# A change to a kernel

A Trainium2 kernel in Tile for eight cores. Each change is traced through the code before it is run; then its result is given, and at the end why.

## The reference

~~~python
import numpy as np
import jax
import jax.numpy as jnp
def _softmax(x, axis=-1):
    return jax.nn.softmax(x, axis=axis)
def _gelu(x):
    return jax.nn.gelu(x, approximate=True)
def _silu(x):
    return jax.nn.silu(x)
def _sigmoid(x):
    return jax.nn.sigmoid(x)
def _layernorm(x, axis=-1, eps=1e-05):
    m = jnp.mean(x, axis=axis, keepdims=True)
    v = jnp.var(x, axis=axis, keepdims=True)
    return (x - m) / jnp.sqrt(v + eps)
def _scatter_add(tgt, idx, src, axis=0):
    return tgt.at[idx].add(src)
def _segment_sum(src, seg, n):
    return jax.ops.segment_sum(src, seg, n)
kernel_name = 'mk_adaln_d1_jaxref_r4_bde05e'
def setup_float32(seed: int=0):
    np.random.seed(seed)
    _w = jnp.asarray
    def _L0_attn_setup():
        import jax, jax.numpy as jnp
        import numpy as np
        ROPE_THETA = 10000.0
        def _apply_rope(x, theta=ROPE_THETA):
            L, d_k = (x.shape[-2], x.shape[-1])
            inv_freq = 1.0 / theta ** (jnp.arange(0, d_k, 2, dtype=jnp.float32) / d_k)
            ang = jnp.arange(L, dtype=jnp.float32)[:, None] * inv_freq[None, :]
            ang = jnp.repeat(ang, 2, axis=-1)
            xr = x.reshape(x.shape[:-1] + (d_k // 2, 2))
            rot = jnp.stack((-xr[..., 1], xr[..., 0]), axis=-1).reshape(x.shape)
            return x * jnp.cos(ang) + rot * jnp.sin(ang)
        key = jax.random.key(0)
        k1, k2, k3 = jax.random.split(key, 3)
        B, L, D = (2, 512, 512)
        std_qkv = np.sqrt(2.0 / (D + 3 * D)).astype(np.float32)
        std_o = np.sqrt(2.0 / (D + D)).astype(np.float32)
        return {'x': jax.random.normal(k1, (B, L, D), dtype=jnp.float32), 'W_qkv': jax.random.normal(k2, (3 * D, D), dtype=jnp.float32) * std_qkv, 'W_o': jax.random.normal(k3, (D, D), dtype=jnp.float32) * std_o}
    _L0_attn_in = _L0_attn_setup()
    def _L0_ffn_setup():
        import jax, jax.numpy as jnp
        import numpy as np
        TOP_K = 2
        key = jax.random.key(0)
        k0, k1, k2, k3 = jax.random.split(key, 4)
        B, S, D, E, H = (4, 256, 512, 16, 256)
        x = jax.random.normal(k0, (B, S, D), jnp.float32) * 0.02
        Wg = jax.random.normal(k1, (E, D), jnp.float32) * 0.02
        balance_bias = jnp.zeros((E,), jnp.float32)
        W1 = jax.random.normal(k2, (E, D, H), jnp.float32) * 0.02
        W2 = jax.random.normal(k3, (E, H, D), jnp.float32) * 0.02
        return {'x': x, 'Wg': Wg, 'balance_bias': balance_bias, 'W1': W1, 'W2': W2}
    _L0_ffn_in = _L0_ffn_setup()
    _L0_c = _w((lambda *s: np.random.randn(*s).astype(np.float32) * 0.05)(4, 512))
    _L0_wmod = _w((lambda *s: np.random.randn(*s).astype(np.float32) * 0.05)(512, 6 * 512) * 512 ** (-0.5))
    _d = {'L0_attn_x': _L0_attn_in['x'], 'L0_attn_W_qkv': _L0_attn_in['W_qkv'], 'L0_attn_W_o': _L0_attn_in['W_o'], 'L0_ffn_Wg': _L0_ffn_in['Wg'], 'L0_ffn_balance_bias': _L0_ffn_in['balance_bias'], 'L0_ffn_W1': _L0_ffn_in['W1'], 'L0_ffn_W2': _L0_ffn_in['W2'], 'L0_c': _L0_c, 'L0_wmod': _L0_wmod}
    _x0 = _d['L0_attn_x']
    _d['L0_attn_x'] = jax.random.normal(jax.random.fold_in(jax.random.key(0), 1), (4, 1024, 512), dtype=_x0.dtype)
    del _x0
    return _d
def reference_float32(L0_attn_x, L0_attn_W_qkv, L0_attn_W_o, L0_ffn_Wg, L0_ffn_balance_bias, L0_ffn_W1, L0_ffn_W2, L0_c, L0_wmod):
    def _L0_attn_ref(x, W_qkv, W_o):
        import jax, jax.numpy as jnp
        import numpy as np
        ROPE_THETA = 10000.0
        def _apply_rope(x, theta=ROPE_THETA):
            L, d_k = (x.shape[-2], x.shape[-1])
            inv_freq = 1.0 / theta ** (jnp.arange(0, d_k, 2, dtype=jnp.float32) / d_k)
            ang = jnp.arange(L, dtype=jnp.float32)[:, None] * inv_freq[None, :]
            ang = jnp.repeat(ang, 2, axis=-1)
            xr = x.reshape(x.shape[:-1] + (d_k // 2, 2))
            rot = jnp.stack((-xr[..., 1], xr[..., 0]), axis=-1).reshape(x.shape)
            return x * jnp.cos(ang) + rot * jnp.sin(ang)
        B, L, D = x.shape
        H = 16
        dh = D // H
        qkv = jnp.einsum('bld,ed->ble', x, W_qkv)
        q, k, v = jnp.split(qkv, 3, axis=-1)
        q = q.reshape(B, L, H, dh).transpose(0, 2, 1, 3)
        k = k.reshape(B, L, H, dh).transpose(0, 2, 1, 3)
        v = v.reshape(B, L, H, dh).transpose(0, 2, 1, 3)
        q = _apply_rope(q)
        k = _apply_rope(k)
        scale = 1.0 / np.sqrt(dh).astype(np.float32)
        att = jnp.einsum('bhqd,bhkd->bhqk', q, k) * scale
        causal = jnp.tril(jnp.ones((L, L), dtype=bool))
        att = jnp.where(causal, att, -jnp.inf)
        p = jax.nn.softmax(att, axis=-1)
        y = jnp.einsum('bhqk,bhkd->bhqd', p, v)
        y = y.transpose(0, 2, 1, 3).reshape(B, L, D)
        return jnp.einsum('bld,ed->ble', y, W_o)
    def _L0_ffn_ref(x, Wg, balance_bias, W1, W2):
        import jax, jax.numpy as jnp
        import numpy as np
        TOP_K = 2
        B, S, D = x.shape
        E = Wg.shape[0]
        xf = x.reshape(-1, D)
        T = xf.shape[0]
        gate_logits = xf @ Wg.T
        gate_scores = jax.nn.sigmoid(gate_logits + balance_bias)
        topk_scores, topk_idx = jax.lax.top_k(gate_scores, TOP_K)
        topk_scores = topk_scores / (topk_scores.sum(-1, keepdims=True) + 1e-06)
        combine = jnp.zeros((T, E), xf.dtype).at[jnp.arange(T)[:, None], topk_idx].add(topk_scores)
        h = jax.nn.silu(jnp.einsum('td,edh->teh', xf, W1))
        out = jnp.einsum('teh,te,ehd->td', h, combine, W2)
        return out.reshape(B, S, D)
    x = L0_attn_x
    mod = (_silu(L0_c) @ L0_wmod).reshape(L0_c.shape[0], 6, 1, -1)
    sa, ca, ga, sb, cb, gb = (mod[:, 0], mod[:, 1], mod[:, 2], mod[:, 3], mod[:, 4], mod[:, 5])
    ga = (2 * (ga >= 0) - 1) * jnp.maximum(jnp.abs(ga), 0.25)
    gb = (2 * (gb >= 0) - 1) * jnp.maximum(jnp.abs(gb), 0.25)
    h = _layernorm(x, axis=-1) * (1 + ca) + sa
    x = x + ga * _L0_attn_ref(h, L0_attn_W_qkv, L0_attn_W_o)
    h = _layernorm(x, axis=-1) * (1 + cb) + sb
    x = x + gb * _L0_ffn_ref(h, L0_ffn_Wg, L0_ffn_balance_bias, L0_ffn_W1, L0_ffn_W2)
    return x
_drawn_inputs = setup_float32
def setup_float32(seed=0):
    import zlib
    import numpy as np
    out = dict(_drawn_inputs(seed))
    spreads = {'L0_ffn_balance_bias': (0.0, 0.8)}
    factors = {'L0_attn_W_qkv': 3.076,
     'L0_attn_W_o': 2.773,
     'L0_ffn_Wg': 4.448,
     'L0_ffn_W1': 4.239,
     'L0_ffn_W2': 4.152}
    for name, (base, spread) in spreads.items():
        noise = np.random.default_rng([zlib.crc32(name.encode()), seed]).standard_normal(out[name].shape)
        drawn = base * np.exp(spread * noise) if base else spread * noise
        out[name] = jnp.asarray(drawn.astype(out[name].dtype))
    for name, factor in factors.items():
        out[name] = (out[name] * factor).astype(out[name].dtype)
    return out
def setup_inputs():
    return {k: jnp.asarray(v).astype(jnp.bfloat16) for k, v in setup_float32(0).items()}
def reference(**inputs):
    out = reference_float32(**{k: v.astype(jnp.float32) for k, v in inputs.items()})
    return jax.tree.map(lambda v: v.astype(jnp.bfloat16), out)
~~~

## The kernel

This version passes the check below.

~~~python
import numpy as np
import ml_dtypes
from concourse import bass, mybir
from concourse.libnrt import PhysicalAddress
from concourse.replica_groups import get_dma_mask_from_physical, logical_to_physical_core_id
BF = mybir.dt.bfloat16
F16 = mybir.dt.float16
F32 = mybir.dt.float32
ALU = mybir.AluOpType
ACT = mybir.ActivationFunctionType
SHIFT = 30.0
NEG = -1.0e30
CAP = 384
RB = 96
SCALE = float(1.0 / np.sqrt(32.0))
def input_shard_spec():
    b = ("core_a", "core_b")
    return {"L0_attn_x": (b, None, None), "L0_c": (b, None)}
def _consts():
    bf = ml_dtypes.bfloat16
    d = np.arange(128) % 32
    inv = 1.0 / 10000.0 ** ((d // 2 * 2).astype(np.float64) / 32.0)
    ang = inv[:, None] * np.arange(1024)[None, :]
    sgn = np.where(d % 2 == 0, -1.0, 1.0)[:, None]
    trig = np.stack([np.cos(ang), np.sin(ang) * sgn], 1)
    ident = np.eye(128)
    tri = np.where(np.arange(128)[None, :] > np.arange(128)[:, None], NEG, 0.0)
    before = (np.arange(128)[:, None] < np.arange(128)[None, :]).astype(np.float32)
    iota = np.concatenate([np.arange(16), np.arange(16) * CAP, 48 - np.arange(48)])[None, :] * np.ones((128, 1))
    hm = (np.arange(128)[:, None] // 32 == np.arange(4)[None, :]).astype(np.float32)
    vis = np.zeros((2, 128, 2), np.float32)
    for h in range(2):
        vis[h, :, 0] = -SHIFT + (0.0 if h == 1 else NEG)
        vis[h, :, 1] = -SHIFT + (0.0 if h == 0 else NEG)
    return dict(
        trig=trig.astype(np.float16), cb=np.concatenate([ident, tri, before, tri.T], 1).astype(bf),
        id16=ident.astype(np.float16), hm=hm.astype(np.float32), vis=vis,
        idf=ident.astype(np.float32), iota=iota.astype(np.float32),
    )
def kernel(tc, ins, outs):
    nc = tc.nc
    x_d, c_d = ins["L0_attn_x"], ins["L0_c"]
    wqkv_d, wo_d = ins["L0_attn_W_qkv"], ins["L0_attn_W_o"]
    wg_d, bb_d = ins["L0_ffn_Wg"], ins["L0_ffn_balance_bias"]
    w1_d, w2_d, wmod_d = ins["L0_ffn_W1"], ins["L0_ffn_W2"], ins["L0_wmod"]
    out_d = outs[0]
    K = {k: nc.inline_tensor(v, name="k_" + k) for k, v in _consts().items()}
    from contextlib import ExitStack
    with ExitStack() as st:
        cp = st.enter_context(tc.sbuf_pool(name="const", bufs=1))
        wk = st.enter_context(tc.sbuf_pool(name="work", bufs=2))
        ps = st.enter_context(tc.psum_pool(name="ps", bufs=1))
        ep_cm = tc.sbuf_pool(name="early", bufs=1)
        ep = ep_cm.__enter__()
        pid = nc.sync.partition_id()
        h = nc.sync.snap(pid % 2)
        hA = nc.sync.snap(h * 128)
        hB = nc.sync.snap(128 - h * 128)
        mhalf = cp.tile([128, 1], F32, name="mhalf")
        nc.gpsimd.memset(mhalf[:], -0.5)
        cb = cp.tile([128, 512], BF, name="cb")
        ident, trineg, before, negkq = cb[:, 0:128], cb[:, 128:256], cb[:, 256:384], cb[:, 384:512]
        id16 = cp.tile([128, 128], F16, name="id16")
        crow = cp.tile([4, 128], BF, name="crow")
        nc.sync.dma_start(crow[:], c_d[:, :].rearrange("o (k p) -> (o k) p", p=128))
        wmod = [ep.tile([128, 4, 1024], BF, name=f"wmod{i}", tag="wmod", bufs=2) for i in range(2)]
        wm_v = wmod_d[:, :].rearrange("(k p) n -> p k n", p=128)
        nc.sync.dma_start(wmod[0][:], wm_v[:, :, 0:1024])
        nc.sync.dma_start(cb[:], K["cb"][:, :])
        nc.sync.dma_start(id16[:], K["id16"][:, :])
        xs, trig = [], []
        def own(p):
            return bass.ds(p * 256 + (hA if p % 2 == 0 else hB), 128)
        def load_x(p):
            t = cp.tile([128, 512], BF, name=f"x{p}")
            nc.sync.dma_start(t[:], x_d[0, own(p), :])
            xs.append(t)
        def load_trig(p):
            t = ep.tile([128, 2, 128], F16, name=f"trig{p}")
            nc.sync.dma_start(t[:], K["trig"][:, :, own(p)])
            trig.append(t)
        load_x(0)
        load_x(1)
        wqn = ep.tile([128, 12, 512], BF, name="wqn")
        wq_v = wqkv_d[:, :].rearrange("(t p) d -> p t d", p=128)
        nc.sync.dma_start(wqn[:, 4:8, :], wq_v[:, 4:8, :])
        load_trig(0)
        for i in (2, 0):
            nc.sync.dma_start(wqn[:, 4 * i : 4 * i + 4, :], wq_v[:, 4 * i : 4 * i + 4, :])
        load_x(2)
        load_x(3)
        hm = cp.tile([128, 4], F32, name="hm")
        nc.sync.dma_start(hm[:], K["hm"][:, :])
        vis = cp.tile([128, 2], F32, name="vis")
        nc.sync.dma_start(vis[:], K["vis"][bass.ds(h, 1), :, :].rearrange("o p t -> (o p) t"))
        for p in range(1, 4):
            load_trig(p)
        won = ep.tile([128, 4, 512], BF, name="won")
        nc.sync.dma_start(won[:], wo_d[:, :].rearrange("(t p) d -> p t d", p=128))
        nc.sync.dma_start(wmod[1][:], wm_v[:, :, 1024:2048])
        def load_late():
            wmod.append(ep.tile([128, 4, 1024], BF, name="wmod2", tag="wqn"))
            xz = xs_d[:, :].rearrange("(z p n) (h d) -> z p (n h) d", z=12, p=128, h=2)
            loads = [(wmod[2][:], wm_v[:, :, 2048:3072])]
            for e in range(0, 16, 2):
                loads.append((w1[:, e : e + 2], w1_d[e : e + 2].rearrange("e (k p) h -> p e k h", p=128)))
                loads.append((w2[:, e : e + 2], w2_d[e : e + 2].rearrange("e (m p) d -> p e m d", p=128)))
            for z in range(12):
                loads.append((xz[z], zz[:, 0:256].unsqueeze(1).broadcast_to([128, 8, 256])))
            done = []
            for dst, src in loads:
                d = nc.sync.dma_start(dst, src)
                if len(done) >= 2:
                    tc.add_manual_dep(d.ins, done[-2].ins.name, mybir.DependencyInfo(mybir.DependencyClass.Sync, mybir.DependencyReason.DATA),
                                      reason="two loads in flight")
                done.append(d)
        wgn = cp.tile([16, 512], BF, name="wgn")
        nc.sync.dma_start(wgn[:], wg_d[:, :])
        bias16 = cp.tile([128, 16], BF, name="bias16")
        nc.sync.dma_start(bias16[:], bb_d[:].rearrange("(o e) -> o e", o=1).broadcast_to([128, 16]))
        idf = cp.tile([128, 128], F32, name="idf")
        nc.sync.dma_start(idf[:], K["idf"][:, :])
        iota = cp.tile([128, 80], F32, name="iota")
        nc.sync.dma_start(iota[:], K["iota"][:, :])
        w1 = cp.tile([128, 16, 4, 256], BF, name="w1")
        w2 = cp.tile([128, 16, 2, 512], BF, name="w2")
        xs_d = nc.dram_tensor("xs_rows", [16 * CAP, 512], BF)
        ys_d = nc.dram_tensor("ys_rows", [16 * CAP, 512], BF)
        comb_d = nc.dram_tensor("comb_rows", [16, 128], BF)
        zz = cp.tile([128, 264], BF, name="zz")
        nc.gpsimd.memset(zz[:], 0.0)
        def gps(shape, dt=F32):
            return ps.tile(shape, dt, name="g", tag="g", bufs=2)
        warm = ps.tile([128, 264], F32, name="warm", tag="acc", bufs=1)
        for _ in range(20):
            nc.tensor.matmul(warm[:], lhsT=zz[:, 0:128], rhs=zz[:], start=True, stop=True)
        pc = gps([128, 4], BF)
        nc.tensor.transpose(pc[:, 0:4], crow[:], ident[0:4, 0:4])
        cT = wk.tile([128, 4], F32, name="cT")
        nc.vector.tensor_copy(cT[:], pc[:, 0:4])
        th0 = wk.tile([128, 4], F32, name="th0")
        nc.scalar.activation(th0[:], cT[:], ACT.Tanh, scale=0.5)
        nc.vector.tensor_scalar(th0[:], th0[:], 1.0, 0.5, ALU.add, ALU.mult)
        sc = cp.tile([128, 4], BF, name="sc")
        nc.vector.tensor_mul(sc[:], th0[:], cT[:])
        scb = cp.tile([128, 4, 128], BF, name="scb")
        for k in range(4):
            nc.vector.tensor_copy(scb[:, k, :], sc[:, k : k + 1].broadcast_to([128, 128]))
        def mod_cols(j, name, add1):
            pm = gps([128, 4])
            for t in range(4):
                for k in range(4):
                    nc.tensor.matmul(
                        pm[:, t : t + 1], lhsT=wmod[j // 2][:, k, j % 2 * 512 + t * 128 : j % 2 * 512 + (t + 1) * 128],
                        rhs=sc[:, k : k + 1], start=(k == 0), stop=(k == 3))
            o = cp.tile([128, 4], F32, name=name)
            nc.vector.tensor_scalar_add(o[:], pm[:], 1.0 if add1 else 0.0)
            return o
        def mod_rows(j, name, add=None):
            pm = gps([128, 512])
            for k in range(4):
                nc.tensor.matmul(pm[:], lhsT=scb[:, k, :], rhs=wmod[j // 2][:, k, j % 2 * 512 : j % 2 * 512 + 512],
                                 start=(k == 0), stop=(k == 3))
            if add is not None:
                o = cp.tile([128, 512], F32, name=name)
                nc.scalar.activation(o[:], pm[:], ACT.Copy, bias=add)
                return o
            s = ep.tile([128, 512], F32, name="gs", tag="gs")
            a = ep.tile([128, 512], F32, name="gabs", tag="gabs")
            nc.vector.tensor_scalar(s[:], pm[:], 0.0, 2.0, ALU.is_ge, ALU.mult)
            nc.vector.tensor_scalar(a[:], pm[:], -1.0, 0.25, ALU.mult, ALU.max)
            nc.vector.tensor_tensor(a[:], a[:], pm[:], ALU.max)
            o = cp.tile([128, 512], F32, name=name)
            nc.vector.scalar_tensor_tensor(o[:], s[:], -1.0, a[:], ALU.add, ALU.mult)
            return o
        wT = ep.tile([128, 4, 1536], BF, name="wT")
        def transpose_w(src, dst, t0, eng=None):
            pt = ps.tile([128, 4, 2, 128], BF, name="pw", tag="S", bufs=2)
            for u in range(2):
                for k in range(4):
                    nc.tensor.transpose(pt[:, k, u, :], src[:, t0 + u, k * 128 : (k + 1) * 128], ident)
            cpy = nc.scalar.copy if eng is None else nc.vector.tensor_copy
            cpy(dst[:, :, t0 * 128 : (t0 + 2) * 128], pt[:].rearrange("p k u e -> p k (u e)"))
        transpose_w(wqn, wT, 4)
        transpose_w(wqn, wT, 6, nc.vector)
        sa = mod_cols(0, "sa", False)
        ca = mod_cols(1, "ca", True)
        def ln_stats(x_ap, nm):
            s6 = wk.tile([128, 6], F32, name="s6" + nm)
            nc.vector.bn_stats(s6[:], x_ap)
            mv = wk.tile([128, 2], F32, name="mv" + nm)
            nc.vector.bn_aggr(mv[:], s6[:])
            rs = wk.tile([128, 1], F32, name="rs" + nm)
            ve = wk.tile([128, 1], F32, name="ve" + nm)
            nc.vector.tensor_scalar_add(ve[:], mv[:, 1:2], 1e-5)
            nc.gpsimd.tensor_tensor(rs[:], ve[:], mhalf[:], ALU.pow)
            return mv, rs
        hT = [None] * 4
        st1 = [ln_stats(xs[p][:], f"a{p}") for p in range(4)]
        def ln1(p):
            hT[p] = ep.tile([128, 4, 128], F16, name="hT", bufs=3)
            mv, rs = st1[p]
            xh = ep.tile([128, 512], F16, name="xh", bufs=3)
            nc.vector.tensor_scalar(xh[:], xs[p][:], mv[:, 0:1], rs[:], ALU.subtract, ALU.mult)
            pt = ps.tile([128, 4, 128], F16, name="px", tag="Y", bufs=1)
            for k in range(4):
                nc.tensor.transpose(pt[:, k, :], xh[:, k * 128 : (k + 1) * 128], id16[:])
            for k in range(4):
                if p < 2 and k % 2:
                    nc.scalar.activation(hT[p][:, k, :], pt[:, k, :], ACT.Identity, bias=sa[:, k : k + 1], scale=ca[:, k : k + 1])
                else:
                    nc.vector.tensor_scalar(hT[p][:, k, :], pt[:, k, :],
                                            ca[:, k : k + 1], sa[:, k : k + 1], ALU.mult, ALU.add)
        kv = [[cp.tile([128, 1040], F16, name=f"kv{p}{w}") for w in range(2)] for p in range(4)]
        kT = [[t[:, 0:512].rearrange("p (c k) -> p c k", c=4) for t in kv[p]] for p in range(4)]
        vv = [[t[:, 512:1040].bitcast(BF).rearrange("p (h d) -> p h d", h=16) for t in kv[p]] for p in range(4)]
        qm = [None] * 4
        for p in range(4):
            nc.gpsimd.memset(vv[p][0][:, :, 32:33], 1.0)
        swap = [i ^ 1 for i in range(32)]
        def qkv(p):
            def rope(g, dst):
                raw = ep.tile([128, 4, 128], F16, name="raw", bufs=3)
                pk = gps([128, 4, 128])
                for ct in range(4):
                    for k in range(4):
                        nc.tensor.matmul(pk[:, ct, :], lhsT=wT[:, k, (g * 4 + ct) * 128 : (g * 4 + ct + 1) * 128],
                                         rhs=hT[p][:, k, :], start=(k == 0), stop=(k == 3))
                nc.scalar.copy(raw[:], pk[:])
                cs = trig[p][:, 0, :].unsqueeze(1).broadcast_to([128, 4, 128])
                sn = trig[p][:, 1, :].unsqueeze(1).broadcast_to([128, 4, 128])
                sh = ep.tile([128, 4, 128], F16, name="sh", bufs=2)
                nc.vector.stream_shuffle(sh[:].rearrange("p a b -> p (a b)"), raw[:].rearrange("p a b -> p (a b)"), swap)
                t1 = ep.tile([128, 4, 128], F16, name="rt", bufs=2)
                nc.gpsimd.tensor_mul(t1[:], raw[:], cs)
                nc.vector.tensor_mul(sh[:], sh[:], sn)
                nc.vector.tensor_add(dst, t1[:], sh[:])
            rope(1, kT[p][0])
            if p == 0:
                transpose_w(wqn, wT, 8)
                transpose_w(wqn, wT, 10, nc.vector)
            pv = ps.tile([128, 512], F32, name="pv", tag="acc", bufs=1)
            for k in range(4):
                nc.tensor.matmul(pv[:], lhsT=hT[p][:, k, :], rhs=wT[:, k, 1024:1536], start=(k == 0), stop=(k == 3))
            (nc.scalar.copy if p < 2 else nc.vector.tensor_copy)(vv[p][0][:, :, 0:32], pv[:].rearrange("p (h d) -> p h d", d=32))
            share(p)
            if p == 0:
                ln1(1)
                transpose_w(wqn, wT, 0)
                transpose_w(wqn, wT, 2, nc.vector)
            qT = ep.tile([128, 4, 128], F16, name="qT", bufs=1)
            rope(0, qT[:])
            qm[p] = cp.tile([128, 4, 4, 128], F16, name=f"qm{p}")
            for j in range(4):
                if p < 2 and j % 2:
                    nc.scalar.activation(qm[p][:, :, j, :], qT[:], ACT.Copy, scale=hm[:, j : j + 1])
                else:
                    nc.vector.tensor_scalar_mul(qm[p][:, :, j, :], qT[:], hm[:, j : j + 1])
        kv_out = [kv[p][1][:] for p in range(4)]
        cs_ = ExitStack()
        sib = cs_.enter_context(tc.collective(replica_groups=[list(range(8))], shared_outs=kv_out, sems=4, alternate_barrier_sems=True))
        def share(p):
            for arm in tc.SwitchCoreId([mybir.EngineType.Pool], n=128):
                me, peer = (logical_to_physical_core_id(q) for q in (arm.logical, arm.logical ^ 1))
                mask, pa = get_dma_mask_from_physical(me, peer), PhysicalAddress.from_phys(peer)
                sib.remote_dma(kv_out[p], kv[p][0][:], remote_sem=sib.sems[p], pid=pa.pnc, routing_id=pa.rid, dma_engine_mask=mask)
                assert bin(get_dma_mask_from_physical(peer, me)).count("1") == 16
            sib.wait_inc(sib.sems[p], 16, acquire=[kv_out[p]])
        nshift = cp.tile([128, 1], F32, name="nshift")
        nc.gpsimd.memset(nshift[:], -SHIFT)
        okc = cp.tile([128, 8], F32, name="okc")
        ys = [cp.tile([128, 16, 32], BF, name=f"y{p}") for p in range(4)]
        def attn(p):
            y = ys[p]
            for hf in range(2):
                Y = ps.tile([128, 8, 33], F32, name="Y", tag="Y", bufs=1)
                nc.tensor.matmul(Y[:].rearrange("p a b -> p (a b)"), lhsT=zz[:, 0:128], rhs=zz[:], start=True, stop=False,
                                 skip_group_check=True)
                for cc in range(2):
                    ct = hf * 2 + cc
                    for kp in range(p + 1):
                        S = ps.tile([128, 2, 512], F32, name="S", tag="S", bufs=2)
                        for w in range(2):
                            nc.tensor.matmul(S[:, w, :], lhsT=kT[kp][w][:, ct, :],
                                             rhs=qm[p][:, ct, :, :].rearrange("p a b -> p (a b)"), start=True,
                                             stop=not (p == 3 and kp == 3 and w == 0))
                            if p == 3 and kp == 3 and w == 0:
                                nc.tensor.matmul(S[:, w, :], lhsT=ident, rhs=negkq.unsqueeze(1).broadcast_to([128, 4, 128]),
                                                 start=False, stop=True)
                        P = wk.tile([128, 2, 4, 128], BF, name="P", bufs=3)
                        if kp < p:
                            nc.scalar.activation(P[:].rearrange("p w a b -> p (w a b)"), S[:].rearrange("p w n -> p (w n)"),
                                                 ACT.Exp, bias=nshift[:], scale=SCALE)
                        else:
                            nc.scalar.activation(P[:, 0].rearrange("p a b -> p (a b)"), S[:, 0, :],
                                                 ACT.Exp, bias=nshift[:], scale=SCALE)
                            nc.scalar.activation(P[:, 1].rearrange("p a b -> p (a b)"), S[:, 1, :],
                                                 ACT.Exp, bias=vis[:, p % 2 : p % 2 + 1], scale=SCALE)
                            if p < 3:
                              nc.gpsimd.affine_select(P[:, 0], P[:, 0], pattern=[[0, 4], [1, 128]],
                                                    compare_op=ALU.is_ge, fill=0.0, base=0, channel_multiplier=-1)
                        for j in range(4):
                            for w in range(2):
                                nc.tensor.matmul(Y[:, cc * 4 + j, :], lhsT=P[:, w, j, :], rhs=vv[kp][w][:, ct * 4 + j, :],
                                                 start=False, stop=(kp == p and w == 1), skip_group_check=True)
                        yield
                l8 = wk.tile([128, 8], F32, name="l8")
                nc.vector.tensor_copy(l8[:], Y[:, :, 32])
                t8 = wk.tile([128, 8], F32, name="t8")
                nc.vector.tensor_single_scalar(t8[:], l8[:], 1e-31, ALU.is_ge)
                nc.vector.scalar_tensor_tensor(t8[:], l8[:], 1e34, t8[:], ALU.is_le, ALU.mult,
                                               accum_out=okc[:, 2 * p + hf : 2 * p + hf + 1])
                rl = wk.tile([128, 8, 1], F32, name="rl")
                nc.vector.reciprocal(rl[:, :, 0], l8[:])
                nc.vector.tensor_mul(y[:, hf * 8 : hf * 8 + 8, :], Y[:, :, 0:32], rl[:].broadcast_to([128, 8, 32]))
        def exact_head(p, hh, ct):
            n = (p + 1) * 256
            S = ps.tile([128, 4, 256], F32, name="Sx", tag="S", bufs=2)
            for kp in range(p + 1):
              for w in range(2):
                nc.tensor.matmul(S[:, kp, w * 128 : (w + 1) * 128], lhsT=qm[p][:].rearrange("p a b q -> p (a b) q")[:, bass.ds(hh, 1), :].rearrange("p o q -> p (o q)"),
                                 rhs=kT[kp][w][:, bass.ds(ct, 1), :].rearrange("p o q -> p (o q)"), start=True, stop=True)
            E = lp.tile([128, 1024], F32, name="E", tag="CB")
            Sf = S[:].rearrange("p a b -> p (a b)")
            if p:
                nc.vector.tensor_copy(E[:, 0 : n - 256], Sf[:, 0 : n - 256])
            nc.vector.tensor_tensor(E[:, n - 256 : n - 128], Sf[:, n - 256 : n - 128], trineg, ALU.add)
            nc.vector.tensor_scalar(E[:, n - 128 : n], Sf[:, n - 128 : n], vis0[:, p % 2 : p % 2 + 1], None, ALU.add)
            mx = lp.tile([128, 1], F32, name="mx")
            nc.vector.reduce_max(mx[:], E[:, 0:n], axis=mybir.AxisListType.X)
            nc.vector.tensor_scalar_mul(mx[:], mx[:], -SCALE)
            Px = lp.tile([128, 1024], BF, name="Px", tag="xT", bufs=2)
            nc.scalar.activation(Px[:, 0:n], E[:, 0:n], ACT.Exp, bias=mx[:], scale=SCALE)
            pt = gps([128, 8, 128], BF)
            for k in range(n // 128):
                nc.tensor.transpose(pt[:, k, :], Px[:, k * 128 : (k + 1) * 128], ident)
            PT = lp.tile([128, 8, 128], BF, name="PT", tag="gD", bufs=2)
            nc.vector.tensor_copy(PT[:, 0 : n // 128, :], pt[:, 0 : n // 128, :])
            po = gps([128, 33])
            for k in range(n // 128):
                nc.tensor.matmul(po[:], lhsT=PT[:, k, :], rhs=vv[k // 2][k % 2][:, bass.ds(hh, 1), :].rearrange("p o d -> p (o d)"),
                                 start=(k == 0), stop=(k == n // 128 - 1))
            rx = lp.tile([128, 1], F32, name="rx")
            nc.vector.reciprocal(rx[:], po[:, 32:33])
            nc.vector.tensor_scalar_mul(ys[p][:, bass.ds(hh, 1), :].rearrange("p o d -> p (o d)"), po[:, 0:32], rx[:])
        def guard_sum(slots):
            c0, c1 = 2 * slots[0], 2 * slots[-1] + 2
            pf = gps([1, 8])
            nc.tensor.matmul(pf[:, 0 : c1 - c0], lhsT=onesf[:], rhs=okc[:, c0:c1], start=True, stop=True)
            fi = wk.tile([1, 1], F32, name="fi")
            nc.vector.reduce_sum(fi[:], pf[:, 0 : c1 - c0], axis=mybir.AxisListType.X)
            ff = wk.tile([1, 1], mybir.dt.int32, name="ff")
            nc.vector.tensor_copy(ff[:], fi[:])
            return ff
        def guard(ff, slots):
            full = 2048 * len(slots)
            good = nc.values_load(ff[0:1, 0:1], min_val=0, max_val=full)
            with tc.If(good < full):
                with tc.For_i(0, 16) as hh:
                    for p in slots:
                        exact_head(p, hh, hh // 4)
        onesf = cp.tile([128, 1], F32, name="onesf")
        nc.gpsimd.memset(onesf[:], 1.0)
        vis0 = cp.tile([128, 2], F32, name="vis0")
        nc.vector.tensor_scalar_add(vis0[:], vis[:], SHIFT)
        GE = (mybir.EngineType.PE, mybir.EngineType.DVE, mybir.EngineType.Activation)
        woT = cp.tile([128, 4, 512], BF, name="woT")
        st_ = {}
        def prep_late():
            g0 = mod_cols(2, "g0", False)
            gs = wk.tile([128, 4], F32, name="gcs")
            ga = wk.tile([128, 4], F32, name="gca")
            nc.vector.tensor_scalar(gs[:], g0[:], 0.0, 2.0, ALU.is_ge, ALU.mult)
            nc.vector.tensor_scalar(ga[:], g0[:], -1.0, 0.25, ALU.mult, ALU.max)
            nc.vector.tensor_tensor(ga[:], ga[:], g0[:], ALU.max)
            nc.vector.scalar_tensor_tensor(ga[:], gs[:], -1.0, ga[:], ALU.add, ALU.mult)
            for t in range(4):
                nc.vector.tensor_scalar_mul(won[:, t, :], won[:, t, :], ga[:, t : t + 1])
            for t0 in (0, 2):
                transpose_w(won, woT, t0, nc.vector)
            st_["sb"] = mod_rows(3, "sb", 0.0)
            st_["cb"] = mod_rows(4, "cbm", 1.0)
            st_["gb"] = mod_rows(5, "gb")
            pg = gps([128, 4, 16], BF)
            for k in range(4):
                nc.tensor.transpose(pg[:, k, :], wgn[:, k * 128 : (k + 1) * 128], ident[0:16, 0:16])
            wgT = cp.tile([128, 4, 16], F32, name="wgT")
            nc.vector.tensor_copy(wgT[:], pg[:])
            st_["wgT"] = wgT
            gate_consts()
        def gate_consts():
            wgT = st_["wgT"]
            pm = ps.tile([128, 64], F32, name="pmg", tag="acc", bufs=1)
            for i, j in enumerate((3, 4)):
                for t in range(4):
                    for k in range(4):
                        nc.tensor.matmul(
                            pm[:, i * 4 + t : i * 4 + t + 1], lhsT=wmod[j // 2][:, k, j % 2 * 512 + t * 128 : j % 2 * 512 + (t + 1) * 128],
                            rhs=sc[:, k : k + 1], start=(k == 0), stop=(k == 3))
            sbc = cp.tile([128, 8], F32, name="sbc")
            nc.vector.tensor_scalar_add(sbc[:, 0:4], pm[:, 0:4], 0.0)
            nc.vector.tensor_scalar_add(sbc[:, 4:8], pm[:, 4:8], 1.0)
            wgs = cp.tile([128, 4, 16], F32, name="wgs")
            nc.vector.tensor_mul(wgs[:], wgT[:], sbc[:, 4:8].unsqueeze(2).broadcast_to([128, 4, 16]))
            pgb = pm[:, 32:64].rearrange("p (a e) -> p a e", a=2)
            for k in range(4):
                nc.tensor.matmul(pgb[:, 0, :], lhsT=sbc[:, k : k + 1].broadcast_to([128, 128]), rhs=wgT[:, k, :], start=(k == 0), stop=(k == 3))
            for k in range(4):
                nc.tensor.matmul(pgb[:, 1, :], lhsT=onesf[:].broadcast_to([128, 128]), rhs=wgs[:, k, :], start=(k == 0), stop=(k == 3))
            gbias = cp.tile([128, 16], F32, name="gbias")
            nc.vector.tensor_add(gbias[:], pgb[:, 0, :], bias16[:])
            gsum = cp.tile([128, 16], F32, name="gsum")
            nc.vector.tensor_scalar_mul(gsum[:], pgb[:, 1, :], -1.0)
            st_.update(wgs=wgs, gbias=gbias, gsum=gsum)
        gall = cp.tile([128, 4, 512], BF, name="gall")
        gsrc = [gall[:, p, :] for p in range(4)]
        idx = [cp.tile([128, 2], mybir.dt.uint32, name=f"idx{p}") for p in range(3)]
        wts = [cp.tile([128, 2], F32, name=f"wt{p}") for p in range(4)]
        Ms = [cp.tile([128, 16], BF, name=f"M{p}") for p in range(3)]
        dg = [cp.tile([128, 2, 128], BF, name=f"dg{p}") for p in range(3)]
        ones = cp.tile([128, 128], BF, name="ones")
        nc.gpsimd.memset(ones[:], 1.0)
        x2s = [None] * 4
        scat = []
        cx = [None] * 4
        m8s = [None] * 4
        def pre(p):
            y = ys[p]
            pt = gps([128, 4, 128], BF)
            yf = y[:].rearrange("p a b -> p (a b)")
            for k in range(4):
                nc.tensor.transpose(pt[:, k, :], yf[:, k * 128 : (k + 1) * 128], ident)
            yT = wk.tile([128, 4, 128], BF, name="yT", bufs=3)
            nc.vector.tensor_copy(yT[:], pt[:])
            yield
            pa = gps([128, 512])
            for k in range(4):
                nc.tensor.matmul(pa[:], lhsT=yT[:, k, :], rhs=woT[:, k, :], start=(k == 0), stop=(k == 3))
            x2 = lp.tile([128, 512], F32, name="x2", bufs=4)
            x2s[p] = x2
            nc.vector.tensor_add(x2[:], pa[:], xs[p][:])
            yield
            pt2 = gps([128, 4, 128])
            for k in range(4):
                nc.tensor.transpose(pt2[:, k, :], x2[:, k * 128 : (k + 1) * 128], idf[:])
            hf = lp.tile([128, 4, 128], F32, name="hf", bufs=2)
            nc.scalar.copy(hf[:], pt2[:])
            mv, rs = ln_stats(x2[:], f"b{p}")
            yield
            plg = gps([128, 16])
            for k in range(4):
                nc.tensor.matmul(plg[:], lhsT=hf[:, k, :], rhs=st_["wgs"][:, k, :], start=(k == 0), stop=(k == 3))
            lg = wk.tile([128, 16], F32, name=f"lg{p}", bufs=1)
            nc.vector.scalar_tensor_tensor(lg[:], st_["gsum"][:], mv[:, 0:1], plg[:], ALU.mult, ALU.add)
            nc.vector.scalar_tensor_tensor(lg[:], lg[:], rs[:], st_["gbias"][:], ALU.mult, ALU.add)
            h2 = lp.tile([128, 512], F32, name="h2", bufs=3)
            nc.vector.tensor_scalar(h2[:], x2[:], mv[:, 0:1], rs[:], ALU.subtract, ALU.mult)
            nc.gpsimd.tensor_mul(h2[:], h2[:], st_["cb"][:])
            h2b = lp.tile([128, 512], BF, name="h2b", bufs=4)
            nc.gpsimd.tensor_add(h2b[:], h2[:], st_["sb"][:])
            hb = None
            if p == 3:
                pt3 = gps([128, 4, 128], BF)
                for k in range(4):
                    nc.tensor.transpose(pt3[:, k, :], h2b[:, k * 128 : (k + 1) * 128], ident)
                hb = lp.tile([128, 4, 128], BF, name="hb")
                nc.vector.tensor_copy(hb[:], pt3[:])
            m8 = wk.tile([128, 8], F32, name=f"m8{p}", bufs=1)
            nc.vector.max(m8[:], lg[:])
            i8 = wk.tile([128, 8], mybir.dt.uint32, name=f"i8{p}", bufs=1)
            nc.vector.max_index(i8[:], m8[:], lg[:])
            if8 = wk.tile([128, 2], F32, name=f"if8{p}", bufs=1)
            nc.vector.tensor_copy(if8[:], i8[:, 0:2])
            oh = wk.tile([128, 2, 16], F32, name=f"oh{p}", bufs=1)
            for c in range(2):
                nc.vector.tensor_scalar(oh[:, c, :], iota[:, 0:16], if8[:, c : c + 1], None, ALU.is_equal)
            m8s[p] = m8
            cx[p] = dict(h2b=h2b, hb=hb, oh=oh)
            yield
        def gate_weights(p):
            m8 = m8s[p]
            sg = wk.tile([128, 2], F32, name=f"sg{p}", bufs=1)
            nc.scalar.activation(sg[:], m8[:, 0:2], ACT.Tanh, scale=0.5)
            ss = wk.tile([128, 1], F32, name=f"ss{p}", bufs=1)
            nc.vector.tensor_scalar(sg[:], sg[:], 1.0, 0.5, ALU.add, ALU.mult)
            nc.vector.reduce_sum(ss[:], sg[:], axis=mybir.AxisListType.X)
            nc.vector.tensor_scalar_add(ss[:], ss[:], 1e-6)
            nc.vector.reciprocal(ss[:], ss[:])
            nc.vector.tensor_scalar_mul(wts[p][:], sg[:], ss[:])
            if p < 3:
                for k in range(2):
                    nc.vector.tensor_scalar_mul(dg[p][:, k, :], ident, wts[p][:, k : k + 1])
        def dispatch(p):
            c = cx[p]
            oh = c["oh"]
            nc.vector.tensor_add(Ms[p][:], oh[:, 0, :], oh[:, 1, :])
            pr = gps([128, 16])
            nc.tensor.matmul(pr[:], lhsT=before, rhs=Ms[p][:], start=True, stop=(p == 0))
            for q in range(p):
                nc.tensor.matmul(pr[:], lhsT=ones[:], rhs=Ms[q][:], start=False, stop=(q == p - 1))
            Rb = wk.tile([128, 16], F32, name=f"Rb{p}", bufs=1)
            nc.vector.tensor_add(Rb[:], pr[:], iota[:, 16:32])
            idf2 = wk.tile([128, 2], F32, name=f"idf2{p}", bufs=1)
            jk = wk.tile([128, 16], F32, name=f"jk{p}", bufs=1)
            for k in range(2):
                nc.vector.scalar_tensor_tensor(jk[:], oh[:, k, :], 1.0, Rb[:], ALU.mult, ALU.mult,
                                               accum_out=idf2[:, k : k + 1])
            nc.vector.tensor_copy(idx[p][:], idf2[:])
            for k in range(2):
                i_ = nc.gpsimd.indirect_dma_start(
                    out=xs_d[:, :], out_offset=bass.IndirectOffsetOnAxis(ap=idx[p][:, k : k + 1], axis=0),
                    in_=c["h2b"][:], in_offset=None)
                for o in scat:
                    tc.declare_no_dep(i_.ins, o.ins, reason="distinct rows")
                scat.append(i_)
        def overflow_list():
            pn = gps([1, 16])
            for q in range(3):
                nc.tensor.matmul(pn[:], lhsT=ones[:, 0:1], rhs=Ms[q][:], start=(q == 0), stop=(q == 2))
            fl = wk.tile([1, 48], F32, name="fl")
            for k in range(3):
                nc.vector.scalar_tensor_tensor(fl[:, k * 16 : k * 16 + 16], pn[:], float(RB) * (k + 1),
                                               iota[0:1, 32 + k * 16 : 48 + k * 16], ALU.is_gt, ALU.mult)
            v8 = wk.tile([1, 8], F32, name="v8")
            nc.vector.max(v8[:], fl[:])
            vi = cp.tile([1, 16], mybir.dt.int32, name="vi")
            nc.vector.tensor_copy(vi[:, 0:8], v8[:])
            nc.vector.tensor_scalar(v8[:], v8[:], -1.0, 48.0, ALU.mult, ALU.add)
            nc.vector.tensor_scalar_min(vi[:, 8:16], v8[:], 47.0)
            return vi
        xs_v = xs_d[:, :].rearrange("(e c) d -> c e d", c=CAP)
        ys_v = ys_d[:, :].rearrange("(e c) d -> c e d", c=CAP)
        def ffn_rows(n, load, w1_of, w2_of, store):
            xe = lp.tile([128, 2, 512], BF, name="xe", bufs=4)
            load(xe)
            yield
            pp = ps.tile([128, 2, 512], F32, name="pp", tag="S", bufs=2)
            pt = pp[:, 0, :].bitcast(BF).rearrange("p (u k t) -> p u k t", u=2, k=4)
            ph = pp[:, 1, :].rearrange("p (u m t) -> p u m t", u=2, m=2)
            for u in range(n):
                for k in range(4):
                    nc.tensor.transpose(pt[:, u, k, 0:RB], xe[0:RB, u, k * 128 : (k + 1) * 128], ident[0:RB, 0:RB])
            xT = lp.tile([128, 2, 4, RB], BF, name="xT", bufs=2)
            for u in range(n):
                nc.vector.tensor_copy(xT[:, u], pt[:, u, :, 0:RB])
            yield
            for u in range(n):
                for m in range(2):
                    for k in range(4):
                        nc.tensor.matmul(ph[:, u, m, 0:RB], lhsT=w1_of(u, k, m), rhs=xT[:, u, k, :], start=(k == 0), stop=(k == 3))
            phf = ph.rearrange("p a b c -> p (a b) c")
            g1 = lp.tile([128, 4, RB], BF, name="g1", bufs=2)
            nc.scalar.activation(g1[:, 0 : 2 * n], phf[:, 0 : 2 * n, 0:RB], ACT.Silu)
            yield
            yo = lp.tile([128, 2, 512], BF, name="yo", bufs=2)
            for u in range(n):
                py = ps.tile([128, 512], F32, name="py", tag=("Y", "g")[u], bufs=1 + u)
                for m in range(2):
                    nc.tensor.matmul(py[0:RB], lhsT=g1[:, 2 * u + m, :], rhs=w2_of(u, m), start=(m == 0), stop=(m == 1))
                (nc.scalar.copy, nc.vector.tensor_copy)[u](yo[0:RB, u, :], py[0:RB])
            store(yo)
            yield
        def sparse(e):
            return ffn_rows(2, lambda xe: nc.sync.dma_start(xe[0:RB], xs_v[0:RB, e : e + 2, :]),
                            lambda u, k, m: w1[:, e + u, k, m * 128 : (m + 1) * 128], lambda u, m: w2[:, e + u, m, :],
                            lambda yo: nc.sync.dma_start(ys_v[0:RB, e : e + 2, :], yo[0:RB]))
        SE = (mybir.EngineType.PE, mybir.EngineType.DVE, mybir.EngineType.Activation, mybir.EngineType.SP)
        def extra(vi, k):
            e = nc.tensor.snap(nc.values_load(vi[0:1, 8 + k : 9 + k], engines=(SE[0],), min_val=0, max_val=47) % 16)
            bs = nc.values_load(vi[0:1, 8 + k : 9 + k], engines=(SE[3],), min_val=0, max_val=47)
            row = nc.sync.snap((bs % 16) * CAP + (bs // 16) * RB + RB)
            return ffn_rows(1, lambda xe: nc.sync.dma_start(xe[0:RB, 0, :], xs_d[bass.ds(row, RB), :]),
                            lambda u, k, m: w1[:, bass.ds(e, 1), k, m * 128 : (m + 1) * 128].rearrange("p o h -> p (o h)"),
                            lambda u, m: w2[:, bass.ds(e, 1), m, :].rearrange("p o h -> p (o h)"),
                            lambda yo: nc.sync.dma_start(ys_d[bass.ds(row, RB), :], yo[0:RB, 0, :]))
        def overflow(vi, k):
            v = nc.values_load(vi[0:1, k : k + 1], engines=SE, min_val=0, max_val=48)
            with tc.If(v > 0):
                run(extra(vi, k))
                if k < 6:
                    overflow(vi, k + 1)
        ygs = [None] * 4
        def gather(p):
            ygs[p] = []
            for k in range(2):
                t = lp.tile([128, 512], BF, name=f"yg{k}", bufs=3)
                nc.gpsimd.indirect_dma_start(out=t[:], out_offset=None, in_=ys_d[:, :],
                                             in_offset=bass.IndirectOffsetOnAxis(ap=idx[p][:, k : k + 1], axis=0))
                ygs[p].append(t)
        def combine(p):
            pc_ = gps([128, 512])
            for k in range(2):
                nc.tensor.matmul(pc_[:], lhsT=dg[p][:, k, :], rhs=ygs[p][k][:], start=(k == 0), stop=(k == 1))
            finish_slot(p, pc_)
        def finish_slot(p, ff_):
            fo = lp.tile([128, 512], F32, name="fo")
            nc.vector.tensor_mul(fo[:], ff_[:], st_["gb"][:])
            nc.vector.tensor_add(gsrc[p], fo[:], x2s[p][:])
        def comb_bcast(p, c):
            oh = c["oh"]
            cf = wk.tile([128, 16], F32, name="cf")
            nc.vector.tensor_scalar_mul(cf[:], oh[:, 0, :], wts[p][:, 0:1])
            comb = wk.tile([128, 16], BF, name="comb")
            nc.vector.scalar_tensor_tensor(comb[:], oh[:, 1, :], wts[p][:, 1:2], cf[:], ALU.mult, ALU.add)
            pct = gps([16, 128], BF)
            nc.tensor.transpose(pct[:], comb[:], ident)
            cT_ = wk.tile([16, 128], BF, name="combT")
            nc.vector.tensor_copy(cT_[:], pct[:])
            nc.sync.dma_start(comb_d[:, :], cT_[:])
            CB = lp.tile([128, 16, 128], BF, name="CB")
            nc.sync.dma_start(CB[:].rearrange("p e t -> p (e t)"), comb_d[:, :].rearrange("(o e) t -> o (e t)", o=1).broadcast_to([128, 2048]))
            c["CB"] = CB
        def moe(p, c):
            hb, CB = c[p]["hb"], c[p]["CB"]
            acc = ps.tile([128, 512], F32, name="acc", tag="acc", bufs=1)
            back = None
            e = 0
            while e < 16:
                n = yield
                ph = ps.tile([128, n, 2, 128], F32, name="phD", tag="S", bufs=2)
                for u in range(n):
                    for m in range(2):
                        for k in range(4):
                            nc.tensor.matmul(ph[:, u, m, :], lhsT=w1[:, e + u, k, m * 128 : (m + 1) * 128],
                                             rhs=hb[:, k, :], start=(k == 0), stop=(k == 3))
                g2 = lp.tile([128, 4, 2, 128], BF, name="gD", bufs=2)
                for v in range(0, n, 2):
                    th = lp.tile([128, 2, 2, 128], BF, name="thD", bufs=3)
                    nc.scalar.activation(th[:], ph[:, v : v + 2], ACT.Silu)
                    nc.vector.tensor_mul(g2[:, v : v + 2], th[:], CB[:, e + v : e + v + 2, :].unsqueeze(2).broadcast_to([128, 2, 2, 128]))
                def w2_step(e=e, n=n, g2=g2):
                    for u in range(n):
                        for m in range(2):
                            nc.tensor.matmul(acc[:], lhsT=g2[:, u, m, :], rhs=w2[:, e + u, m, :],
                                             start=(e + u == 0 and m == 0), stop=(e + u == 15 and m == 1))
                yield
                if back is not None:
                    back()
                back = w2_step
                e += n
            back()
            finish_slot(p, acc)
            yield "end"
        is0 = nc.sync.snap(pid)
        out_b = out_d[:, :, :]
        def landing(p):
            two = [kv[p][w][:, 0:1024].bitcast(BF).rearrange("q (h d) -> q h d", h=2) for w in (1, 0)]
            four = qm[p][:].rearrange("q a b d -> q (a b d)").bitcast(BF).rearrange("q (b h d) -> q b h d", b=2, h=2)
            return [two[0], two[1], four[:, 0], four[:, 1]]
        def send(p):
            land = landing(p)
            outs_ = [land[0], land[1], qm[p][:]]
            with tc.collective(replica_groups=[list(range(8))], shared_outs=outs_, sems=1, alternate_barrier_sems=True) as cc:
                (recv,) = cc.sems
                for arm in tc.SwitchCoreId([mybir.EngineType.Pool], n=128):
                    r = arm.logical % 8
                    base = arm.logical - r
                    phys = [logical_to_physical_core_id(base + q) for q in range(8)]
                    if r == 0:
                        total = sum(bin(get_dma_mask_from_physical(q, phys[0])).count("1") for q in phys[1:])
                        cc.wait_entry_barrier(synchronizes=outs_)
                        cc.wait_inc(recv, total, acquire=outs_)
                    else:
                        dst = PhysicalAddress.from_phys(phys[0])
                        cc.remote_dma(land[r // 2][:, (r ^ p) % 2, :], gsrc[p], remote_sem=recv, pid=dst.pnc,
                                      routing_id=dst.rid, dma_engine_mask=get_dma_mask_from_physical(phys[r], phys[0]))
        def store(p):
            land = landing(p)
            with tc.If(is0 == 0):
                m = p % 2
                o = p * 256 + m * 128
                nc.sync.dma_start(out_b[0, o : o + 128, :], gsrc[p])
                o = p * 256 + (1 - m) * 128
                nc.sync.dma_start(out_b[0, o : o + 128, :], land[0][:, 1 - m, :])
                for b in range(1, 4):
                    nc.sync.dma_start(out_b[b, p * 256 : p * 256 + 256, :].rearrange("(h q) d -> q h d", h=2), land[b])
        def start(p):
            ln1(p)
            qkv(p)
        def run(g, n=10**6):
            for _ in range(n):
                if next(g, "end") == "end":
                    return
        load_late()
        ln1(0)
        qkv(0)
        qkv(1)
        ln1(2)
        run(attn(0))
        qkv(2)
        ln1(3)
        run(attn(1))
        qkv(3)
        cs_.close()
        g2 = attn(2)
        run(g2, 5)
        prep_late()
        run(g2)
        ep_cm.__exit__(None, None, None)
        lp = st.enter_context(tc.sbuf_pool(name="late", bufs=1, reuse_waits="tile"))
        g3 = attn(3)
        ff = guard_sum([0, 1, 2])
        run(g3, 3)
        guard(ff, [0, 1, 2])
        def full(p):
            yield from pre(p)
            dispatch(p)
            yield
        gens = [full(p) for p in range(3)]
        for t in range(7):
            for p in range(3):
                if 0 <= t - p < 5:
                    run(gens[p], 1)
        vi = overflow_list()
        run(g3)
        ff = guard_sum([3])
        guard(ff, [3])
        last = pre(3)
        run(last, 1)
        items = [sparse(e) for e in range(0, 16, 2)]
        items.insert(6, extra(vi, 0))
        n = len(items)
        def step(i):
            if i < n:
                run(items[i], 1)
        step(0)
        step(1)
        run(last, 1)
        step(2)
        step(0)
        step(0)
        step(1)
        dense = moe(3, cx)
        for i in range(n):
            run(last, 1)
            step(i + 1)
            step(i + 3)
            step(i + 2)
            step(i)
            if i == 4:
                gate_weights(3)
                comb_bcast(3, cx[3])
            if 3 <= i < 6:
                gate_weights(i - 3)
        next(dense)
        def w1_pair():
            dense.send(2)
        def w2_pair():
            next(dense)
        w1_pair()
        w2_pair()
        w1_pair()
        overflow(vi, 1)
        for p in range(3):
            gather(p)
        w2_pair()
        w1_pair()
        w2_pair()
        combine(0)
        send(0)
        store(0)
        w1_pair()
        w2_pair()
        combine(1)
        send(1)
        store(1)
        w1_pair()
        w2_pair()
        combine(2)
        send(2)
        store(2)
        for _ in range(3):
            w1_pair()
            w2_pair()
        send(3)
        store(3)
~~~

## The check

Each version is built for the chip and then run in the instruction-level simulator with its race detector on. The run must end, and the outputs must be finite and agree with the reference within bounds. A version can fail by a data race, a semaphore race, a deadlock, NaN or inf, wrong values, a read of memory that it has not written, or a refusal by the build. The simulator fills memory that was never written with NaN and refuses most reads of bytes that still belong to an earlier tile. Tile gives a tile its slot at its first write; tiles of one tag take their slots in the order in which the code first writes them, while other ready work may be reordered; a deadlock over slots is found when the kernel is built. The race detector takes semaphore waits and drains, with what follows from them, as order. Queue order serves between TensorE's matmuls and transposes, except in the row-tile case below; on another engine it does not order a compute instruction's write after an earlier compute instruction's read, whatever the distance. It also counts as data races, when nothing orders them, two engines on one PSUM bank and 32-partition quadrant, reads included; two matmuls from different row tiles of one tiling mode into one bank and quadrant; and two Pool instructions in which different Q7 cores both read or both write the same 16 partitions, the cores being counted from each operand's start partition. A wait on an engine's compute instruction covers its earlier compute instructions. Most reads of SBUF or PSUM bytes last written under another tensor's name are refused, padding included.

## Change 1, to the kernel above

~~~diff
--- before.py
+++ after.py
@@ -519,7 +519,7 @@
                 nc.tensor.matmul(pn[:], lhsT=ones[:, 0:1], rhs=Ms[q][:], start=(q == 0), stop=(q == 2))
             fl = wk.tile([1, 48], F32, name="fl")
             for k in range(3):
-                nc.vector.scalar_tensor_tensor(fl[:, k * 16 : k * 16 + 16], pn[:], float(RB) * (k + 1),
+                nc.vector.scalar_tensor_tensor(fl[:, k * 16 : k * 16 + 16], pn[:], float(RB) * (k + 1) + 16.0,
                                                iota[0:1, 32 + k * 16 : 48 + k * 16], ALU.is_gt, ALU.mult)
             v8 = wk.tile([1, 8], F32, name="v8")
             nc.vector.max(v8[:], fl[:])
~~~

### Trace

1. There is one hunk, inside `overflow_list`. The threshold of the three `scalar_tensor_tensor` instructions changes from `float(RB) * (k + 1)` to that plus 16.0. With `RB = 96` the thresholds become 112, 208 and 304 instead of 96, 192 and 288. The shapes, `fl`, `pn`, pools, tags, banks and semaphores do not change.

2. Is the new operand legal? It is still an fp32 immediate beside one PSUM input (`pn[:]`, [1,16]) and one SBUF input (`iota`). No second PSUM tensor appears, and the output slice `fl[:, k*16 : k*16+16]` is the same. The counts are small integers, exact in fp32. This closes with no build risk, and no order changes.

3. What does the list mean? `iota` columns 32..79 hold 48 - n for n = 0..47, and n = k*16 + e. An entry is 48 - n if expert e has more rows than the threshold, else 0. `nc.vector.max` gives the eight largest, and `vi[:, 8:16]` becomes min(48 - v, 47), so n comes back. `extra` takes `e = n % 16` and `row = (n % 16) * CAP + (n // 16) * RB + RB`. Entry k=0 of expert e therefore stands for rows e*384+96 to e*384+191. Before the change it was listed when the count was at least 97; now only at 113 or more.

4. Does the processed block move with the threshold? `sparse(e)` stores `ys_v[0:RB, e : e + 2, :]`, rows 0..95 of each expert, for all eight pairs. `extra` still starts at `RB`. Neither covers rows 96..111 of an expert that is not listed. An expert with 100 tokens gets rows 0..95 from `sparse`, and rows 96..99 from nobody. An expert with 113 is listed and all its rows up to 191 are computed. The corresponding gaps at higher levels are counts 193..208 and 289..304.

5. Does the unconditional `extra(vi, 0)` close the gap? With an empty list, v8 = 0, so 48 is capped to 47: e = 15, rows 15*384+288 and on. This is not the missing block. With a non-empty list it takes the first listed entry. `overflow(vi, 1)` then runs only while entries are positive. An unlisted expert gets no extra block, barring that fallback block of expert 15.

6. Who reads the missing rows? `dispatch` computes `Rb` as rank plus e*384 and writes `idx[p]`; nothing clamps ranks to 96. `gather(p)` reads `ys_d` at that index into `yg0`/`yg1`. A token with rank 98 reads row e*384+98.

7. Were those rows filled otherwise? `load_late` writes zeros from `zz` through `xz`, a view of `xs_d` only. `ys_d` is written only by the two stores above. The rows therefore hold the simulator's NaN fill. `combine(p)` multiplies `dg[p][:, k, :]`, a diagonal, by `ygs[p][k]`. The contraction runs over all 128 tokens and 0 * NaN is NaN, so one such row spoils the whole slot's `pc_`, then `gsrc[p]` and the output. It is not a quiet small error.

8. Does any count fall in 97..112? A core dispatches 3*128 tokens with two experts each: 768 entries, mean 48 over 16. The scores use `L0_ffn_Wg` at 0.02*4.448 = 0.089, times sqrt(512), about 2.0 of logit spread for a normalised row. The balance bias has spread 0.8. The largest of 16 such biases is near 1.4, the second near 1.0. The second-best score among the others lies near 2.6, so the favoured expert is taken with chance near P(z > 0.6) = 0.27, about 105 of 384; the second about 0.21, near 82. Per-core scatter is 8 or more, and attention correlates tokens. Over eight cores and the top few experts, at least one count in 97..112 is very probable. The exact counts depend on drawn values that are not on the page.

9. Is the wide margin absorbed elsewhere, as by slot 3? Slot 3 goes through `moe`, dense over all experts, and adds nothing to `Ms`, which has three entries. It does not rescue the others.

10. Weighing: no race, wait or space problem arises. The fault depends on the data: a count of 97..112 on any core leaves `ys_rows` entries unwritten, and `gather` brings them into `combine`. The source is an unwritten read, but it shows as the NaN fill spreading through the combining matmul, so NaN is forecast ahead of a refused read. A pass remains only if no core has such a count.

Verdict before the run: it produces NaN or inf (chance of passing: 8 in 100).

### Result

The version produced NaN or inf.

~~~text
concourse.bass_interp.WorkerFailure: Worker process crashed during simulation: 1 (exit code 1), 2 (exit code 1), 5 (exit code 1)
Worker 1 raised bass_rust.NonfiniteError: ys_rows has 2560 nan elements, 3.90625% of the runs that the gather moves
(The other workers' errors are in this exception's `raised`, and on stderr.)
~~~

## Trying a fix

Steps 4 and 7 found it. On worker 1 one gather meets 2560 NaN elements, five rows of 512 and 3.90625% of its 128 rows, in `ys_rows`. The threshold of 112 stays, so the unconditional blocks must cover 112 rows, the extra blocks start there, and `CAP` must hold them.

~~~diff
--- before.py
+++ after.py
@@ -11,6 +11,7 @@
 SHIFT = 30.0
 NEG = -1.0e30
-CAP = 384
+CAP = 400
 RB = 96
+RS = RB + 16
 SCALE = float(1.0 / np.sqrt(32.0))
 def input_shard_spec():
@@ -101,11 +102,11 @@
         def load_late():
             wmod.append(ep.tile([128, 4, 1024], BF, name="wmod2", tag="wqn"))
-            xz = xs_d[:, :].rearrange("(z p n) (h d) -> z p (n h) d", z=12, p=128, h=2)
+            xz = xs_d[:, :].rearrange("(z p n) (h d) -> z p (n h) d", z=10, p=128, h=2)
             loads = [(wmod[2][:], wm_v[:, :, 2048:3072])]
             for e in range(0, 16, 2):
                 loads.append((w1[:, e : e + 2], w1_d[e : e + 2].rearrange("e (k p) h -> p e k h", p=128)))
                 loads.append((w2[:, e : e + 2], w2_d[e : e + 2].rearrange("e (m p) d -> p e m d", p=128)))
-            for z in range(12):
-                loads.append((xz[z], zz[:, 0:256].unsqueeze(1).broadcast_to([128, 8, 256])))
+            for z in range(10):
+                loads.append((xz[z], zz[:, 0:256].unsqueeze(1).broadcast_to([128, 10, 256])))
             done = []
             for dst, src in loads:
@@ -531,5 +532,5 @@
         xs_v = xs_d[:, :].rearrange("(e c) d -> c e d", c=CAP)
         ys_v = ys_d[:, :].rearrange("(e c) d -> c e d", c=CAP)
-        def ffn_rows(n, load, w1_of, w2_of, store):
+        def ffn_rows(n, r, load, w1_of, w2_of, store):
             xe = lp.tile([128, 2, 512], BF, name="xe", bufs=4)
             load(xe)
@@ -540,16 +541,16 @@
             for u in range(n):
                 for k in range(4):
-                    nc.tensor.transpose(pt[:, u, k, 0:RB], xe[0:RB, u, k * 128 : (k + 1) * 128], ident[0:RB, 0:RB])
-            xT = lp.tile([128, 2, 4, RB], BF, name="xT", bufs=2)
+                    nc.tensor.transpose(pt[:, u, k, 0:r], xe[0:r, u, k * 128 : (k + 1) * 128], ident[0:r, 0:r])
+            xT = lp.tile([128, 2, 4, r], BF, name="xT", bufs=2)
             for u in range(n):
-                nc.vector.tensor_copy(xT[:, u], pt[:, u, :, 0:RB])
+                nc.vector.tensor_copy(xT[:, u], pt[:, u, :, 0:r])
             yield
             for u in range(n):
                 for m in range(2):
                     for k in range(4):
-                        nc.tensor.matmul(ph[:, u, m, 0:RB], lhsT=w1_of(u, k, m), rhs=xT[:, u, k, :], start=(k == 0), stop=(k == 3))
+                        nc.tensor.matmul(ph[:, u, m, 0:r], lhsT=w1_of(u, k, m), rhs=xT[:, u, k, :], start=(k == 0), stop=(k == 3))
             phf = ph.rearrange("p a b c -> p (a b) c")
-            g1 = lp.tile([128, 4, RB], BF, name="g1", bufs=2)
-            nc.scalar.activation(g1[:, 0 : 2 * n], phf[:, 0 : 2 * n, 0:RB], ACT.Silu)
+            g1 = lp.tile([128, 4, r], BF, name="g1", bufs=2)
+            nc.scalar.activation(g1[:, 0 : 2 * n], phf[:, 0 : 2 * n, 0:r], ACT.Silu)
             yield
             yo = lp.tile([128, 2, 512], BF, name="yo", bufs=2)
@@ -557,18 +558,18 @@
                 py = ps.tile([128, 512], F32, name="py", tag=("Y", "g")[u], bufs=1 + u)
                 for m in range(2):
-                    nc.tensor.matmul(py[0:RB], lhsT=g1[:, 2 * u + m, :], rhs=w2_of(u, m), start=(m == 0), stop=(m == 1))
-                (nc.scalar.copy, nc.vector.tensor_copy)[u](yo[0:RB, u, :], py[0:RB])
+                    nc.tensor.matmul(py[0:r], lhsT=g1[:, 2 * u + m, :], rhs=w2_of(u, m), start=(m == 0), stop=(m == 1))
+                (nc.scalar.copy, nc.vector.tensor_copy)[u](yo[0:r, u, :], py[0:r])
             store(yo)
             yield
         def sparse(e):
-            return ffn_rows(2, lambda xe: nc.sync.dma_start(xe[0:RB], xs_v[0:RB, e : e + 2, :]),
+            return ffn_rows(2, RS, lambda xe: nc.sync.dma_start(xe[0:RS], xs_v[0:RS, e : e + 2, :]),
                             lambda u, k, m: w1[:, e + u, k, m * 128 : (m + 1) * 128], lambda u, m: w2[:, e + u, m, :],
-                            lambda yo: nc.sync.dma_start(ys_v[0:RB, e : e + 2, :], yo[0:RB]))
+                            lambda yo: nc.sync.dma_start(ys_v[0:RS, e : e + 2, :], yo[0:RS]))
         SE = (mybir.EngineType.PE, mybir.EngineType.DVE, mybir.EngineType.Activation, mybir.EngineType.SP)
         def extra(vi, k):
             e = nc.tensor.snap(nc.values_load(vi[0:1, 8 + k : 9 + k], engines=(SE[0],), min_val=0, max_val=47) % 16)
             bs = nc.values_load(vi[0:1, 8 + k : 9 + k], engines=(SE[3],), min_val=0, max_val=47)
-            row = nc.sync.snap((bs % 16) * CAP + (bs // 16) * RB + RB)
-            return ffn_rows(1, lambda xe: nc.sync.dma_start(xe[0:RB, 0, :], xs_d[bass.ds(row, RB), :]),
+            row = nc.sync.snap((bs % 16) * CAP + (bs // 16) * RB + RS)
+            return ffn_rows(1, RB, lambda xe: nc.sync.dma_start(xe[0:RB, 0, :], xs_d[bass.ds(row, RB), :]),
                             lambda u, k, m: w1[:, bass.ds(e, 1), k, m * 128 : (m + 1) * 128].rearrange("p o h -> p (o h)"),
                             lambda u, m: w2[:, bass.ds(e, 1), m, :].rearrange("p o h -> p (o h)"),
~~~

Rows 0..111 are always computed, and listed blocks cover 112..207, 208..303 and 304..399, so the thresholds match without gaps. The last block ends at row 6400 of `xs_d`, and ten zero loads of 640 rows fill it. `xT` stays within the slot it shares with `Px`; `g1` grows by 256 bytes per partition over two buffers. The remaining risks are SBUF room and a refusal of the new shapes, both small. Chance of passing: 87 in 100.

The patched version passed the check.

The pass confirms that 112 unconditional rows and extra blocks from row 112 close the gap while the new thresholds stay. That is a cure; the patched version was not run on a chip. The price is larger `xs_rows` and `ys_rows` and 16 more rows per expert. No run shows that each extra level was used.

## Why change 1 failed

The rule comes from the code: each rank that `dispatch` can put into `idx` needs a row of `ys_d` that the unconditional block or a listed extra block stores. Before the change, `sparse` ended and the first extra block began at `RB`, and the threshold was also `RB`, so no count fell between them.

On a chip the failing version would be harmed too (not run): those tokens would receive whatever `ys_rows` held before instead of their expert's output.

The trace in hindsight. The forecast was right. Steps 4, 6 and 7 decided it.

Step 10 is false in "it shows as the NaN fill spreading through the combining matmul": the message is raised on the runs that the gather moves, so the check stopped at `gather`, before `combine`. Step 7's spread through `pc_` is correct arithmetic but was not reached.

Step 8 rested on an estimate of the routing counts. The result settles that doubt for worker 1; it does not give the counts.

The patched version keeps the thresholds and moves the rows to meet them.

To carry over. When a threshold that selects overflow blocks changes, compare it with the last row that the unconditional path writes and the first row of the overflow block, and check who writes the rows for each count in between.
